# A change to a kernel

A Trainium2 kernel in raw Bass. Each change is traced through the code before it is run; then its result is given, and at the end why.

## The inputs

From the reference program:

~~~python
kernel_name = 'mk_conv_preact_d4_conv_nhwc64_r2_b68665'
~~~

The reference program's inputs, by name, type and shape:

~~~text
x: float32 [1, 256, 256, 32]
L0_conv_src_mask: int32 [1, 256]
L0_conv_norm_scale: float32 [32]
L0_conv_norm_bias: float32 [32]
L0_conv_Wl: float32 [32, 64]
L0_conv_bl: float32 [64]
L0_conv_Wr: float32 [32, 64]
L0_conv_br: float32 [64]
L0_conv_Wlg: float32 [32, 64]
L0_conv_blg: float32 [64]
L0_conv_Wrg: float32 [32, 64]
L0_conv_brg: float32 [64]
L0_conv_Wog: float32 [32, 64]
L0_conv_bog: float32 [64]
L0_conv_out_norm_scale: float32 [64]
L0_conv_out_norm_bias: float32 [64]
L0_conv_Wo: float32 [64, 32]
L0_conv_bo: float32 [32]
L1_conv_src_mask: int32 [1, 256]
L1_conv_norm_scale: float32 [32]
L1_conv_norm_bias: float32 [32]
L1_conv_Wl: float32 [32, 64]
L1_conv_bl: float32 [64]
L1_conv_Wr: float32 [32, 64]
L1_conv_br: float32 [64]
L1_conv_Wlg: float32 [32, 64]
L1_conv_blg: float32 [64]
L1_conv_Wrg: float32 [32, 64]
L1_conv_brg: float32 [64]
L1_conv_Wog: float32 [32, 64]
L1_conv_bog: float32 [64]
L1_conv_out_norm_scale: float32 [64]
L1_conv_out_norm_bias: float32 [64]
L1_conv_Wo: float32 [64, 32]
L1_conv_bo: float32 [32]
L2_conv_src_mask: int32 [1, 256]
L2_conv_norm_scale: float32 [32]
L2_conv_norm_bias: float32 [32]
L2_conv_Wl: float32 [32, 64]
L2_conv_bl: float32 [64]
L2_conv_Wr: float32 [32, 64]
L2_conv_br: float32 [64]
L2_conv_Wlg: float32 [32, 64]
L2_conv_blg: float32 [64]
L2_conv_Wrg: float32 [32, 64]
L2_conv_brg: float32 [64]
L2_conv_Wog: float32 [32, 64]
L2_conv_bog: float32 [64]
L2_conv_out_norm_scale: float32 [64]
L2_conv_out_norm_bias: float32 [64]
L2_conv_Wo: float32 [64, 32]
L2_conv_bo: float32 [32]
L3_conv_W_in: float32 [32, 128]
L3_conv_conv_w: float32 [64, 4]
L3_conv_conv_b: float32 [64]
L3_conv_W_x: float32 [64, 34]
L3_conv_W_dt: float32 [2, 64]
L3_conv_b_dt: float32 [64]
L3_conv_A_log: float32 [64, 16]
L3_conv_D_skip: float32 [64]
L3_conv_W_out: float32 [64, 32]
~~~

## The kernel

This version passes the check below. Parts that the changes do not touch are left out, as marked.

~~~python
from contextlib import ExitStack
import concourse.bass as bass
from concourse import mybir
P = 128
F32 = mybir.dt.float32
BF16 = mybir.dt.bfloat16
I32 = mybir.dt.int32
ALU = mybir.AluOpType
ACT = mybir.ActivationFunctionType
def mamba_layer(nc, shared, dt_dram, out):
    T, N = out.shape[2], out.shape[1]
    DM = 32
    D = 64
    TAPS = 4
    G = 4
    NG = N // G
    SUB = 2
# ... lines 18 to 20 left out
    DG = 8
    S = 2 * DG
# ... lines 23 to 25 left out
    LAG = 5
    AHEAD = 2
    DGS = (0, 4, 1, 5, 2, 6, 3, 7)
    POOL_U = (5, 10, 15)
    UB_RING = 2
    with ExitStack() as ctx:
        def sb(name, shape, dt=F32):
            return ctx.enter_context(nc.sbuf_tensor("m_" + name, shape, dt))
        def ps(name, shape, dt=F32):
            return ctx.enter_context(nc.psum_tensor("m_" + name, shape, dt))
# ... lines 36 to 51 stand in the diff
        dtx = [sb(f"dtx{i}", [P, W]) for i in range(2)]
        bs = [sb(f"bs{q}", [P, W]) for q in range(2)]
        cs = [sb(f"cs{q}", [P, W]) for q in range(2)]
        dtb = [sb(f"dtb{i}", [P, W]) for i in range(DTB_RING)]
        da = sb("da", [P, DA_RING, 2 * SUB, T])
        hs = sb("hs", [P, H_RING, W])
        ub = [sb(f"ub{i}", [P, W]) for i in range(UB_RING)]
        zeros = sb("zeros", [P, 2 * SUB])
        gated = sb("gated", [P, W])
        fin = sb("fin", [P, HALF])
# ... lines 62 to 114 stand in the diff
        (dt_spread, xg_ready, xg_first, dtx_ready,
         b_ready, da_ready, u_done, ub_ready, h_ready, hc_ready, hc_used,
         y_taken, y_gated, o_ready, fin_done, stored) = map(sem, names)
        misc_ready = [sem(f"misc_ready{i}") for i in range(2)]
        misc_used = [sem(f"misc_used{i}") for i in range(2)]
        dt_stored = [sem(f"dt_stored{i}") for i in range(2)]
        dtb_loaded = [sem(f"dtb_loaded{i}") for i in range(DTB_RING)]
# ... lines 122 to 205 left out
        with nc.Block() as block:
            @block.tensor
            def _(pe):
# ... lines 209 to 282 left out
                def steps(k, par, s, first, last):
                    if s == "drain":
                        late = range(S + 1 - LAG, S, 2)
# ... lines 286 to 327 left out
            def _(a):
# ... lines 329 to 336 left out
                def pre(k, par, op):
# ... lines 338 to 351 left out
                    elif op == "silu x":
                        for q in range(2):
                            a.wait_ge(misc_ready[q], use(k, "x") + 1)
                            nc.scalar.activation(act[par][:, half(q)], misc[q][:, :], ACT.Silu,
                                                 bias=conv_b).then_inc(misc_used[q], 1)
# ... lines 357 to 361 left out
                    elif op == "silu":
# ... lines 363 to 366 left out
                        for q in range(2):
                            a.wait_ge(misc_ready[q], use(k, "x") + 1)
                            nc.scalar.activation(act[par][:, half(q)], misc[q][:, :], ACT.Silu,
                                                 bias=conv_b).then_inc(misc_used[q], 1)
# ... lines 371 to 417 left out
                def decay(k, par, s, first):
# ... lines 419 to 430 left out
                    nc.scalar.activation(to[:, :, 1:T], rows, ACT.Exp, scale=a_neg[:, dg:dg + 1]).then_inc(da_ready, 1)
                def decays_of(s):
                    late = [s + 1] if (s + 1) % S in POOL_U else []
                    return late + ([s + AHEAD] if (s + AHEAD) % S not in POOL_U else [])
# ... lines 435 to 440 left out
                def post(k, par, op):
# ... lines 442 to 446 left out
                    nc.scalar.copy(fin[:, :], py[0 if k == CHUNKS - 1 else 1][:, :]).then_inc(fin_done, 1)
                schedule("scalar", pre, steps, post)
            @block.vector
            def _(v):
                def first_xg(q):
# ... lines 452 to 458 stand in the diff
                def first_dtx(q):
                    v.wait_ge(misc_used[q], use(0, "dt") + 1)
                    nc.vector.tensor_tensor(dtx[0][:, half(q)], dt[:, half(q)], act[0][:, half(q)], ALU.mult).then_inc(dtx_ready, 1)
                def pre(k, par, op):
                    if op in ("xg0", "xg1"):
                        first_xg(int(op[2]))
                    else:
                        first_dtx(int(op[3]))
                def steps(k, par, s, first, last):
                    g = S * k + s
                    q, dg = divmod(s, DG)
                    if dg == 0:
                        v.wait_ge(misc_used[0], use(k, f"bq{q}") + 1)
                        v.wait_ge(misc_used[1], use(k, f"bq{q}") + 1)
                    decays, products = da[:, s % DA_RING, :, :].rearrange("p r t -> p (r t)"), pb[s % 2][:, :]
                    if s in POOL_U:
                        j = pool_products(k, s)
                        v.wait_ge(ub_ready, j + 1)
                        decays, products = pb[s % 2][:, :], ub[j % UB_RING][:, :]
                    else:
                        j = dve_products(k, s)
                        v.wait_ge(b_ready, j + 1)
                        nc.vector.tensor_tensor(products, products, bs[q][:, :], ALU.mult).then_inc(u_done, 1)
                        v.wait_ge(u_done, j + 1)
                    v.wait_ge(da_ready, g + 1)
                    if not (first and s < H_RING):
                        v.wait_ge(hc_used, g - H_RING + 1)
                    nc.vector.tensor_tensor_scan(hs[:, g % H_RING, :], decays, products, 0.0, ALU.mult, ALU.add).then_inc(h_ready, 1)
                schedule("vector", pre, steps, None)
            @block.gpsimd
            def _(g_):
                def steps(k, par, s, first, last):
                    g = S * k + s
                    q, dg = divmod(s, DG)
                    if dg == 0:
                        g_.wait_ge(misc_used[0], use(k, f"cq{q}") + 1)
                        g_.wait_ge(misc_used[1], use(k, f"cq{q}") + 1)
                    g_.wait_ge(h_ready, g + 1)
                    nc.gpsimd.tensor_tensor(hs[:, g % H_RING, :], hs[:, g % H_RING, :], cs[q][:, :],
                                            ALU.mult).then_inc(hc_ready, 1)
                def gate(k, par, q):
                    g_.wait_ge(y_taken, 2 * k + q + 1)
                    g_.wait_ge(misc_used[q], use(k, "z") + 1)
                    nc.gpsimd.tensor_tensor(gated[:, half(q)], gated[:, half(q)], act[par][:, W + q * HALF:W + (q + 1) * HALF],
                                            ALU.mult).then_inc(y_gated, 1)
                def pre(k, par, op):
                    if op == "gate0":
                        return gate(k, par, 0)
                    if op[0] == "u":
                        j, q = pool_products(k, int(op[1:])), int(op[1:]) // DG
                        for n in range(2):
                            g_.wait_ge(misc_used[n], use(k, op) + 1)
                        nc.gpsimd.tensor_tensor(ub[j % UB_RING][:, :], ub[j % UB_RING][:, :], bs[q][:, :], ALU.mult).then_inc(ub_ready, 1)
                        return
                    q = int(op[3])
                    g_.wait_ge(misc_used[q], use(k, "dt") + 1)
                    nc.gpsimd.tensor_tensor(dtx[par][:, half(q)], dt[:, half(q)], act[par][:, half(q)], ALU.mult).then_inc(dtx_ready, 1)
                schedule("gpsimd", pre, steps, lambda k, par, op: gate(k, par, 1))
            @block.sync
            def _(sp):
                def steps(k, par, s, first, last):
                    g = S * k + s
                    q, i = divmod(s, DG)
                    if s == (2 if first else 0):
                        sp.wait_ge(dt_stored[par], stores_of(k, par))
                    if first and s < 2:
                        return
                    if not (first and s < DTB_RING):
                        sp.wait_ge(da_ready, g - DTB_RING + 1)
                    dg = DGS[i]
                    rows = dt_dram[par, q, DG * dg:DG * dg + DG, :, :].rearrange("d n c -> d (n c)")
                    sp.dma_start(dtb[s % DTB_RING][:, :],
                                 bass.AP(rows.tensor, rows.offset, [[0, P // DG], [W, DG], [1, W]])
                                 ).then_inc(dtb_loaded[s % DTB_RING], 16)
                def pre(k, par, op):
                    for q in range(2):
                        sp.wait_ge(misc_used[q], use(k, "dt") + 1)
                    if not early(k, 2):
                        sp.wait_ge(da_ready, S * (k - 1))
                    for n in range(2):
                        sp.dma_start(dt_dram[par, :, :, n, :].rearrange("q d c -> d q c"),
                                     dt[D * n:D * n + D, :].rearrange("d (q c) -> d q c", q=2)).then_inc(dt_stored[par], 16)
                def post(k, par, op):
                    sp.wait_ge(fin_done, k + 1)
                    for g in range(G):
                        sp.dma_start(out[:, SUB * k + g * NG:SUB * k + g * NG + SUB, :],
                                     fin[DM * g:DM * g + DM, :].rearrange("p (n t) -> p n t", n=SUB)).then_inc(stored, 16)
                schedule("sync", pre, steps, post)
                sp.wait_ge(stored, 16 * G * CHUNKS)
ROWS = COLS = 256
C = 32
HID = 64
# ... lines 551 to 554 left out
UNITS = 16
LAYERS = 3
# ... lines 557 to 559 left out
HC = 4
WIN_B = P - 2 * BAND
ROW_C = ROWS - 16
def triangle_layers(nc, w, scratch, x3, shared):
# ... lines 564 to 566 left out
    with ExitStack() as ctx:
        def sb(name, shape, dt=F32):
            return ctx.enter_context(nc.sbuf_tensor("t_" + name, shape, dt))
        def sem(name):
            return ctx.enter_context(nc.semaphore("t_" + name))
# ... lines 572 to 584 left out
        avg, center32, mean32, center64 = (sb(n, [P, P]) for n in ("avg", "center32", "mean32", "center64"))
# ... lines 586 to 593 left out
        stats = shared.stats
        bias, mean_var, group_dev, eps = (small[:, a:b] for a, b in ((0, 5), (5, 7), (7, 9), (9, 11)))
        gn_scale, gn_mean, norm_b = (small[:, i:i + 1] for i in (11, 12, 13))
        bank = [ctx.enter_context(nc.psum_tensor(f"t_bank{i}", [P, UNIT], F32)) for i in range(8)]
# ... lines 598 to 607 left out
        def x_unit(n):
            o = BAND + n * UNIT
            return xc[:, o:o + UNIT]
        def xn_unit(n):
            return xn[:, n * UNIT:(n + 1) * UNIT]
        def first_row(n, p):
            return P * (n // UNITS) + HID * p + 4 * (n % UNITS)
# ... lines 615 to 624 left out
        BLOCKS1 = [list(range(8 * b, 8 * b + 8)) for b in range(4)]
        BLOCKS3 = [list(range(a, b)) for a, b in ((0, 8), (8, 14), (14, 22), (22, 28), (28, 32))]
# ... lines 627 to 631 left out
        def plan():
# ... lines 633 to 650 left out
            at = 0
            for b, blk in enumerate(BLOCKS3):
                root = A3_STEP[blk[-1]] + (2 if blk[-1] < A3[-1] else 1)
                steps[root]["root3"].append(b)
                at = max(at, root)
                for n in blk[::2]:
                    steps[at + 1]["bc3"] += [n, n + 1]
                    at += 2 if at < 69 else 1
            per_step = [0] * 2 + [3] * 10 + [2]
            where = [s for k, s in zip(per_step, range(30, 43)) for _ in range(k)]
# ... lines 661 to 666 left out
        STEPS = plan()
        LOADS = [[] for _ in STEPS]
        for n in A3:
            LOADS[A3_STEP[n] - {14: 3, 15: 2}.get(n, 1)].append(n)
        tile_step = {t: s for s, st in enumerate(STEPS) for t in st["band"]}
        def band_bank(t):
            st = STEPS[tile_step[t]]
            j = st["band"].index(t)
            return ((1, 7, 0) if tile_step[t] >= LAST_C1 else (0, 7))[j] if tile_step[t] < A3_STEP[0] else (7, 2, 3)[j]
        def bc1_bank(n):
# ... lines 677 to 683 stand in the diff
            tiles, gates, late_gates, squares, blocks = 0, 0, 0, 0, 0
            release = {}
            last_tile, last_gate = {}, {}
            stores, loads = [0] * T_RING, [0] * T_RING
            win_loads, win_stores = [0] * W_RING, [0] * W_RING
# ... lines 689 to 692 left out
            def take_tile(key):
# ... lines 694 to 696 left out
                at[key] = slot
# ... lines 698 to 715 left out
            for l in range(LAYERS):
# ... lines 717 to 779 left out
                for q in range(TILES // 2):
                    slot = chunks % W_RING
                    chunks += 1
                    at[l, "chunk", q] = slot
# ... lines 784 to 788 left out
            return use, at, release
        use, at, release = numbering()
        last_chunk = TILES // 2 - 1
        full = [sem(f"full{i}") for i in range(8)]
        free = [sem(f"free{i}") for i in range(8)]
        tile_stored = [sem(f"tile_stored{i}") for i in range(T_RING)]
        tile_loaded = [sem(f"tile_loaded{i}") for i in range(T_RING)]
        win_loaded = [sem(f"win_loaded{i}") for i in range(W_RING)]
        win_stored = [sem(f"win_stored{i}") for i in range(W_RING)]
        x_loaded = [sem(f"x_loaded{i}") for i in range(4)]
# ... lines 799 to 808 stand in the diff
            (w_o, "w_o"), (vec32, "vec32"), (vec64, "vec64"), (mask_i, "mask_rows"), (mask_ki, "mask_cols"))
        ALL_W = 16 * len(layer_loads)
        L_STORES = LC_LOADS = 4
        CORNER_LOADS = 8
        def tile_free(eng, key):
# ... lines 814 to 817 left out
            if kind == "r":
                eng.wait_ge(tile_stored[at[before]], use[l, "stored", n, p])
            else:
                eng.wait_ge(full[2], use[l, "y1", n])
        X_GROUP = lambda n: 0 if n < 16 else 1 if n < 24 else 2 if n < 28 else 3
        def hand_over(eng, lo, hi, groups=range(COLS // HID), arrived=shared.x_in):
            for g in groups:
                eng.dma_start(shared.xm[C * g:C * g + C, lo:hi, :], x3[:, lo:hi, HID * g:HID * g + HID]
                              ).then_inc(arrived, 16)
        with nc.Block() as block:
            @block.sync
            def _(sp):
                for part in range(4):
                    o = 16 * COLS * part
                    sp.dma_start(xc[:, BAND + o:BAND + o + 16 * COLS], w["x_cm"][:, o:o + 16 * COLS]).then_inc(x_loaded[part], 16)
                def store_right(l, n):
                    for p in range(2):
                        sp.wait_ge(free[2 + p], use[l, "val", n, p])
# ... lines 836 to 838 left out
                def out_stored(l, q):
                    for slot in range(W_RING):
                        sp.wait_ge(win_stored[slot], use[l, "outs", q][slot])
# ... lines 842 to 870 left out
                def store_x(n):
                    sp.wait_ge(x_done, 2 * UNITS * (LAYERS - 1) + n + 1)
                    for g in range(4):
                        row = first_row(n, g // 2) + (g % 2 ^ n % 2)
                        sp.dma_start(x3[:, row:row + 3:2, :],
                                     x_unit(n)[C * g:C * g + C, :].rearrange("c (r k) -> c r k", r=2)).then_inc(x_stored[X_GROUP(n)], 16)
                for l in range(LAYERS):
                    if l > 0:
                        sp.wait_ge(full[3], use[l - 1, "y2", 2 * UNITS - 1])
                        sp.wait_ge(free[3], use[l - 1, "y2", 2 * UNITS - 1])
                    for dst, name in layer_loads:
                        sp.dma_start(dst[tuple(slice(None) for _ in dst.shape)], w[f"l{l}_{name}"]).then_inc(w_loaded, 16)
                    for s, st in enumerate(STEPS):
# ... lines 884 to 890 left out
                        if l == LAYERS - 1:
                            if s == 61:
                                t = TILES - 1
                                sp.wait_ge(full[band_bank(t)], use[l, "band", t])
                                for dst, name in shared.weights:
# ... lines 896 to 901 stand in the diff
            def _(pe):
                def wait_bank(b, key):
                    if use[key] > 1:
                        pe.wait_ge(free[b], use[key] - 1)
                def prepare(l):
                    pe.wait_ge(stat_done, 2 * l + 1)
                    wait_bank(0, (l, "mean"))
                    nc.tensor.matmul(bank[0][:, 0:1], avg[:, :], mean_var[:, 0:1], start=True, stop=True).then_inc(full[0], 1)
                    pe.wait_ge(stat_done, 2 * l + 2)
                    wait_bank(1, (l, "dev"))
                    nc.tensor.matmul(bank[1][:, 0:1], avg[:, :], group_dev[:, 1:2], start=True, stop=True).then_inc(full[1], 1)
# ... lines 913 to 915 left out
                def bias_columns(l):
                    pe.wait_ge(w_loaded, ALL_W * (l + 1))
                    wait_bank(3, (l, "bias"))
# ... lines 919 to 1012 left out
                for l in range(LAYERS):
                    prepare(l)
                    for s, st in enumerate(STEPS):
# ... lines 1016 to 1053 left out
                        for n in st["y1"]:
                            wait_bank(2, (l, "y1", n))
# ... lines 1056 to 1059 left out
                        for n in st["y1"]:
                            output(2, n, w_o, [tile[:, at[l, "v", n, p], :] for p in range(2)]).then_inc(full[2], 1)
                        for n in st["y2"]:
                            output(3, n, w_ob, [gate_slot(at[l, "open", n, p]) for p in range(2)]).then_inc(full[3], 1)
# ... lines 1064 to 1075 left out
                        for n in st["v1"]:
                            b, i = in_block1[n]
                            cg = 32 * (i % 4)
                            if i == 0:
                                first_square(l, "root1", b)
                            if n % 4 == 0:
                                pe.wait_ge(sq1_done, 2 * UNITS * l + n + 4)
                            nc.tensor.matmul(bank[6][cg:cg + 32, :], var1[:, i // 4, :], sq[:, at[l, "sq1", n] % SQ_RING, :],
# ... lines 1084 to 1089 stand in the diff
                    a.dma_start(dst[tuple(slice(None) for _ in dst.shape)], w[name]).then_inc(consts, 16)
                LOGS, SIGS = "natural_log_exp_and_others", "sigmoid_and_others"
                loaded_set = [None]
                def tables(name):
                    if loaded_set[0] != name:
                        a.preload_act_table_set(name)
                        loaded_set[0] = name
                def norm_root(l):
                    tables(LOGS)
                    a.wait_ge(full[1], use[l, "dev"])
                    if l == 0:
                        a.wait_ge(zeroed, 1)
                    nc.scalar.activation(gn_scale[:, :], bank[1][:, 0:1], ACT.Ln, bias=eps[:, 0:1]).then_inc(free[1], 1)
                    a.wait_ge(free[1], use[l, "dev"])
                    nc.scalar.activation(gn_scale[:, :], gn_scale[:, :], ACT.Exp, scale=-0.5).then_inc(gn_rs, 1)
                last_bc = {}
                for l in range(LAYERS):
                    for kind, bc, blocks, bc_bank in (("root1", "bc1", BLOCKS1, bc1_bank), ("root3", "bc3", BLOCKS3, bc3_bank)):
                        for b, blk in enumerate(blocks):
                            last_bc[use[l, kind, b][0]] = bc_bank(blk[-1]), use[l, bc, blk[-1]]
                def root(l, kind, b, rows):
# ... lines 1111 to 1116 left out
                    nc.scalar.activation(rstd[0:rows, k % 2, :], bank[6][0:rows, :], ACT.Ln, bias=eps[0:rows, 1:2]).then_inc(log_done, 1)
                    a.wait_ge(log_done, k)
                    nc.scalar.activation(rstd[0:rows, k % 2, :], rstd[0:rows, k % 2, :], ACT.Exp, scale=-0.5).then_inc(rstd_done, 1)
# ... lines 1120 to 1159 left out
                for l in range(LAYERS):
                    norm_root(l)
                    a.wait_ge(free[2], use[l, "shift"])
                    for st in STEPS:
# ... lines 1164 to 1167 left out
                        for n in st["a1"]:
                            a.wait_ge(full[n % 2], use[l, "c1", n])
                            if l > 0:
                                a.wait_ge(x_done, 2 * UNITS * (l - 1) + n + 1)
                            nc.scalar.activation(xn_unit(n), bank[n % 2][:, :], ACT.Identity, bias=norm_b[:, 0:1]).then_inc(free[n % 2], 1)
# ... lines 1173 to 1181 left out
                        for n in st["a3"]:
# ... lines 1183 to 1185 left out
                            for p in range(2):
                                q = at[l, "sq3", n, p]
# ... lines 1188 to 1190 left out
                        for n in st["y1"]:
# ... lines 1192 to 1196 left out
                        for n in st["gate1"]:
                            tables(SIGS)
                            for p in range(2):
                                key = (l, "sig", n, p)
                                a.wait_ge(full[4 + p], use[l, "gate", n, p])
                                gate_free(key)
                                nc.scalar.activation(gate[:, at[key], :], bank[4 + p][:, :], ACT.Sigmoid, bias=bias[:, 3:4]).then_inc(free[4 + p], 1)
# ... lines 1204 to 1215 stand in the diff
                nc.vector.memset(xc[:, BAND + 2 * HALFROWS * COLS:], 0.0)
                nc.vector.memset(eps[:, 0:1], 1e-5)
                nc.vector.memset(eps[:, 1:2], 1e-6).then_inc(zeroed, 1)
                for part in range(4):
                    v.wait_ge(x_loaded[part], 16)
                    for n in range(8 * part, 8 * part + 8):
                        m = nc.vector.bn_stats(stats[:, n, :], x_unit(n))
                m.then_inc(gn_mid, 1)
                def prepare(l):
                    v.wait_ge(gn_mid, l + 1)
                    nc.vector.bn_aggr(mean_var[:, :], stats[:, :, :]).then_inc(stat_done, 1)
                    v.wait_ge(full[0], use[l, "mean"])
                    v.wait_ge(stat_done, 2 * l + 1)
                    nc.vector.tensor_copy(gn_mean[:, :], bank[0][:, 0:1]).then_inc(gn_out, 1)
                    nc.vector.tensor_tensor(group_dev[:, 0:1], bank[0][:, 0:1], mean_var[:, 0:1], ALU.subtract).then_inc(free[0], 1)
                    v.wait_ge(free[0], use[l, "mean"])
                    nc.vector.scalar_tensor_tensor(group_dev[:, 1:2], group_dev[:, 0:1], group_dev[:, 0:1],
                                                   mean_var[:, 1:2], ALU.mult, ALU.add).then_inc(stat_done, 1)
                    v.wait_ge(consts, 16 * len(const_loads))
                    v.wait_ge(gn_rs, l + 1)
                    nc.vector.tensor_scalar(norm_w[:, :], center32[:, :], gn_scale[:, 0:1], None, ALU.mult).then_inc(gn_out, 1)
                    v.wait_ge(full[2], use[l, "shift"])
                    nc.vector.tensor_scalar(norm_b[:, :], bank[2][:, 0:1], -1.0, None, ALU.mult).then_inc(free[2], 1)
                def scale_weights(l):
                    v.wait_ge(w_loaded, ALL_W * (l + 1))
                    v.wait_ge(full[3], use[l, "bias"])
                    nc.vector.tensor_tensor(bias[:, :], bank[3][:, 0:5], vec64[:, 0:5], ALU.add).then_inc(free[3], 1)
                    v.wait_ge(free[3], use[l, "bias"])
# ... lines 1244 to 1247 left out
                    nc.vector.tensor_scalar(w_ob[:, :], w_o[:, :], vec64[:, 6:7], None, ALU.mult).then_inc(mask_done, 1)
                    v.wait_ge(mask_done, l + 1)
                    nc.vector.tensor_scalar(w_o[:, :], w_o[:, :], vec64[:, 5:6], None, ALU.mult).then_inc(w_scaled, 1)
                def left_side(l, part):
                    for w_ in range(2) if part == 1 else ():
                        v.wait_ge(lroot_done, 2 * l + w_ + 1)
                        nc.vector.tensor_tensor(xd[:, w_, :], xd[:, w_, :], sd[:, w_, :], ALU.mult).then_inc(lnorm_done, 1)
                    for p in range(2) if part in (2, 3) else ():
# ... lines 1256 to 1258 left out
                        for odd in range(2):
                            o = P // 2 * w_ + HALFROWS * odd + HALFROWS // 2 * p
                            pick = lambda t: t.rearrange("p (a b r) -> p a b r", b=2, r=2 * TAPS_B)[:, :, odd, :]
                            m = nc.vector.scalar_tensor_tensor(
                                left[:, o:o + HALFROWS // 2, :].rearrange("p (a r) d -> p a (r d)", r=2), pick(bank[2 + p][:, 0:DIAG]),
                                bias[:, 0:1], pick(sl[:, p, :]), ALU.add, ALU.mult)
# ... lines 1265 to 1270 left out
                    for again in range(2):
                        nc.vector.tensor_tensor(l4, l4, mask_rows[:, :, BAND:BAND + 1].to_broadcast(
                            [P, P, TAPS_B]), ALU.mult).then_inc(l_masked, 1)
                        v.wait_ge(l_masked, 3 * l + 1 + again)
                    nc.vector.tensor_tensor(l4, l4, mask_rows, ALU.mult).then_inc(l_masked, 1)
                def normalize(l, n):
# ... lines 1277 to 1282 stand in the diff
                    v.wait_ge(full[b], use[l, "band", t])
                    if j == 0 and use[l, "out", q] > 16:
                        v.wait_ge(win_stored[slot], use[l, "out", q] - 16)
                    nc.vector.tensor_tensor(vwin[:, slot, UNIT * j:UNIT * j + UNIT].rearrange("p (h k) -> p h k", k=COLS),
                                            bank[b][:, :].rearrange("p (h k) -> p h k", k=COLS),
                                            mask_k[:, :].unsqueeze(1).to_broadcast([P, 2, COLS]), ALU.mult).then_inc(free[b], 1)
                for l in range(LAYERS):
                    prepare(l)
                    for s, st in enumerate(STEPS):
                        for n in st["bc1"] if s >= LAST_C1 else ():
                            normalize(l, n)
                        for _ in st["weights"]:
                            scale_weights(l)
                        for part in st["left"]:
                            left_side(l, part)
                        for n in st["bc3"]:
                            b = bc3_bank(n)
# ... lines 1300 to 1305 stand in the diff
                                                           ALU.add, ALU.add).then_inc(free[3], 1)
                        split = 1
                        for t in st["band"][:split]:
                            band(l, t)
                        for n in st["a3"]:
                            for p in range(2):
                                slot = at[l, "v", n, p]
                                v.wait_ge(sq3_done, 4 * UNITS * l + 2 * n + p + 1)
                                v.wait_ge(free[4 + p], use[l, "og", n, p])
                                nc.vector.tensor_tensor(tile[:, slot, :], bank[p][:, :], gate_slot(at[l, "open", n, p]),
                                                        ALU.mult).then_inc(free[p], 1)
                        for n in st["val1"]:
                            for p in range(2):
# ... lines 1319 to 1321 left out
                                tile_free(v, key)
                                nc.vector.scalar_tensor_tensor(tile[:, at[key], :], bank[2 + p][:, :], bias[:, 1:2],
                                                               gate[:, at[l, "sig", n, p], :], ALU.add, ALU.mult).then_inc(free[2 + p], 1)
                        for n in st["bc1"] if s < LAST_C1 else ():
# ... lines 1326 to 1336 stand in the diff
                    for slot in range(T_RING):
                        if use[l, "stores", n][slot]:
                            g_.wait_ge(tile_stored[slot], use[l, "stores", n][slot])
                def load_window(l, q):
                    slot = at[l, "chunk", q]
                    if q == 0:
                        right_stored(l, UNITS - 1)
                    if q == 16:
                        right_stored(l, 2 * UNITS - 1)
                    if q >= W_RING:
                        t = 2 * (q - W_RING) + 1
                        g_.wait_ge(full[band_bank(t)], use[l, "band", t])
                    if q < 32:
                        w_, hc = divmod(q, 16)
                        row = w_ * WIN_B
                        g_.dma_start(rwin[:, slot, :], r_dram[row:row + P, HC * hc:HC * hc + HC, :].rearrange("j h k -> j (h k)")
# ... lines 1353 to 1357 left out
                def store_left(l):
                    g_.wait_ge(free[7], use[l, "lt", 2])
                    for w_ in range(2):
                        for odd in range(2):
                            o = HALFROWS * (2 * w_ + odd)
                            g_.dma_start(bass.AP(left_dram.tensor, left_dram.offset + (P * w_ + 4 * odd) * LEFT,
                                                 [[8 * LEFT, 16], [2 * LEFT, 2], [1, 2 * LEFT]]),
                                         left_t[o:o + HALFROWS, :, :, :].rearrange("p e d h -> p (e d h)")).then_inc(l_stored, 16)
                def load_left(l):
                    g_.wait_ge(l_stored, 16 * L_STORES * (l + 1))
# ... lines 1368 to 1381 left out
                def build_left(l, q):
                    slot = at[l, "chunk", q]
                    w_, hc = divmod(q, 16)
                    if q == 0:
                        g_.wait_ge(lc_loaded, 16 * LC_LOADS * (l + 1))
                        g_.wait_ge(consts, 16 * len(const_loads))
                    if q >= W_RING:
                        t = 2 * (q - W_RING) + 1
                        g_.wait_ge(full[band_bank(t)], use[l, "band", t])
                    if q == 32:
                        g_.wait_ge(corner_loaded, 16 * CORNER_LOADS * (l + 1))
                    if q < 32:
                        nc.gpsimd.tensor_tensor(lwin[:, slot, :].rearrange("p (h m c) -> p h m c", h=HC, c=TAPS_B),
                                                band_mask[:, :].rearrange("p (m c) -> p m c", c=TAPS_B).unsqueeze(1).to_broadcast(
                                                    [P, HC, 15, TAPS_B]),
                                                lc[:, w_, :, HC * hc:HC * hc + HC].rearrange("p c h -> p h c").unsqueeze(2).to_broadcast(
                                                    [P, HC, 15, TAPS_B]), ALU.mult).then_inc(l_built, 1)
                    else:
                        nc.gpsimd.tensor_tensor(lwin[:, slot, :].rearrange("p (e m) -> p e m", e=HC)[:, :, BAND:BAND + P].rearrange(
                                                    "p e (h i) -> p e h i", h=8),
                                                block_mask[:, :].rearrange("p (h i) -> p h i", h=8).unsqueeze(1).to_broadcast([P, HC, 8, 16]),
                                                corner[:, :, HC * (q - 32):HC * (q - 32) + HC].rearrange("p i e -> p e i").unsqueeze(2).to_broadcast(
                                                    [P, HC, 8, 16]), ALU.mult).then_inc(l_built, 1)
                for l in range(LAYERS):
                    for s, st in enumerate(STEPS):
                        for n in st["a1"]:
                            q = at[l, "sq1", n]
                            g_.wait_ge(free[n % 2], use[l, "c1", n])
                            if q >= SQ_RING:
                                g_.wait_ge(var_done, q - SQ_RING + 1)
                            nc.gpsimd.tensor_tensor(sq[:, q % SQ_RING, :], xn_unit(n), xn_unit(n), ALU.mult).then_inc(sq1_done, 1)
                        for n in st["bc3"]:
                            g_.wait_ge(free[bc3_bank(n)], use[l, "bc3", n])
                            nc.gpsimd.tensor_tensor(x_unit(n), x_unit(n), xn_unit(n), ALU.add).then_inc(x_done, 1)
                            if l == LAYERS - 1 and 18 <= n < 26:
                                if n == 18:
# ... lines 1418 to 1426 stand in the diff
                                build_left(l, t // 2)
                        if s == 16:
                            store_left(l)
                        if s == 19:
# ... lines 1431 to 1433 left out
def _layout(f):
    import numpy as np
    def zeros(*s):
        return np.zeros(s, np.float32)
    def two_blocks(t):
        r, c = t.shape
        b = zeros(2 * r, 2 * c)
# ... lines 1441 to 1484 left out
    W_in, conv_w, W_x = f["L3_conv_W_in"], f["L3_conv_conv_w"], f["L3_conv_W_x"]
    w_in, w_z, taps = zeros(P, P), zeros(P, P), zeros(P, 2, P)
# ... lines 1487 to 1494 left out
    wx_dt, w_dt, w_bc, w_out, w_skip = zeros(4, P), zeros(4, P), zeros(P, 2, P), zeros(P, 64), zeros(P, P)
    for n in range(2):
        wx_dt[2 * n:2 * n + 2, 64 * n:64 * n + 64] = W_x[:, 0:2].T
        w_dt[2 * n:2 * n + 2, 64 * n:64 * n + 64] = f["L3_conv_W_dt"]
        for b in range(2):
            w_bc[64 * n:64 * n + 64, b, :] = np.repeat(W_x[:, 2 + 16 * b:18 + 16 * b], 8, axis=1)
        w_out[64 * n:64 * n + 64, 32 * n:32 * n + 32] = f["L3_conv_W_out"]
    np.fill_diagonal(w_skip, np.tile(f["L3_conv_D_skip"], 2))
    a["wx_dt"], a["w_dt"], a["w_bc"], a["w_out"], a["w_skip"] = wx_dt, w_dt, w_bc, w_out, w_skip
    a["vecs"] = np.tile(np.stack([f["L3_conv_conv_b"], f["L3_conv_b_dt"]], 1), (2, 1))
    a["a_log"] = f["L3_conv_A_log"].reshape(8, 8, 16).transpose(2, 1, 0).reshape(P, 8)
    a["eye"] = np.eye(P, dtype=np.float32)
    spread = zeros(2, 8, 8, 8, 16, 8)
    for g in range(8):
        for d in range(8):
            spread[:, g, d, g, :, d] = 1
    a["spread"] = spread.reshape(P, 8, P)
    a["gather"] = spread[0].reshape(64, 8, P).transpose(2, 1, 0)[:, 0:4, 0:32]
    return {n: np.ascontiguousarray(t) for n, t in a.items()}
class Shared:
    def __init__(self, nc, ctx):
        self.big = ctx.enter_context(nc.sbuf_tensor("big", [P, ROWS * COLS // 4], F32))
        self.late = ctx.enter_context(nc.sbuf_tensor("late", [P, 3 * HC * COLS], F32))
# ... lines 1518 to 1524 stand in the diff
                                   ("w_skip", P, (P,)), ("vecs", P, (2,)), ("a_log", P, (8,)), ("spread", P, (8, P)),
                                   ("gather", P, (4, C)), ("eye", P, (P,))):
            size = shape[0] * (shape[1] if len(shape) > 1 else 1)
# ... lines 1528 to 1533 stand in the diff
        triangle_layers(nc, w, scratch, x3, shared)
        nc.all_engine_barrier()
        mamba_layer(nc, shared, dt_dram, out)
def kernel(**inputs):
# ... lines 1538 to 1544 left out
    left_dram = nc.dram_tensor("left_factor", (ROWS, 2 * TAPS_B, HID), F32, kind="Internal").ap()
    corner_dram = nc.dram_tensor("corner_out", (16, HID, COLS), F32, kind="Internal").ap()
    r_dram = nc.dram_tensor("right_factor", (ROWS, HID, COLS), F32, kind="Internal").ap()
    v_dram = nc.dram_tensor("band_out", (ROWS, HID, COLS), F32, kind="Internal").ap()
    x3 = nc.dram_tensor("x_layer3", (C, ROWS, COLS), F32, kind="Internal").ap()
    out = nc.dram_tensor("out_cm", (C, COLS, ROWS), F32, kind="ExternalOutput").ap()
# ... lines 1551 to 1554 left out
~~~

## The check

Each version is built for the chip and then run in the instruction-level simulator with its race detector on. The run must end, and the outputs must be finite and agree with the reference within bounds. A version can fail by a data race, a semaphore race, a deadlock, NaN or inf, wrong values, a read of memory that it has not written, or a refusal by the build. The simulator fills memory that was never written with NaN and refuses most reads of bytes that still belong to an earlier tile. The race detector takes semaphore waits and drains, with what follows from them, as order. Queue order serves between TensorE's matmuls and transposes, except in the row-tile case below; on another engine it does not order a compute instruction's write after an earlier compute instruction's read, whatever the distance. It also counts as data races, when nothing orders them, two engines on one PSUM bank and 32-partition quadrant, reads included; two matmuls from different row tiles of one tiling mode into one bank and quadrant; and two Pool instructions in which different Q7 cores both read or both write the same 16 partitions, the cores being counted from each operand's start partition. A wait on an engine's compute instruction covers its earlier compute instructions. Most reads of SBUF or PSUM bytes last written under another tensor's name are refused, padding included.

## Change 1, to the kernel above

~~~diff
--- before.py
+++ after.py
@@ -36,16 +36,10 @@
         def sem(name):
             return ctx.enter_context(nc.semaphore("m_" + name))
         xm = shared.xm
-        eps = sb("eps", [P, 1])
-        mean_var = sb("mean_var", [P, 2])
-        group_dev = sb("group_dev", [P, 2])
-        gn_scale = sb("gn_scale", [P, 1])
-        gn_bias = sb("gn_bias", [P, 1])
-        (avg, w_in, conv_w, w_z, wx_dt, w_dt, w_bc, w_out, w_skip, vecs, a_log, spread, gather, eye) = (t for t, _ in shared.weights)
-        w_conv = sb("w_conv", [P, TAPS // 2, P])
-        w_dt2 = sb("w_dt2", [P, P])
+        gn_scale, gn_bias, w_conv, w_dt2, a_neg = shared.gn_scale, shared.gn_bias, shared.w_conv, shared.w_dt2, shared.a_neg
+        w_z, w_bc, w_out, w_skip, vecs, spread, gather, eye = (
+            shared.by_name[n] for n in ("w_z", "w_bc", "w_out", "w_skip", "vecs", "spread", "gather", "eye"))
         conv_b, b_dt = (vecs[:, i:i + 1] for i in range(2))
-        a_neg = sb("a_neg", [P, DG])
         xg = [sb(f"xg{i}", [P, 2, SUB, TAPS - 1 + T]) for i in range(2)]
         act = [sb(f"act{i}", [P, 2 * W]) for i in range(2)]
         dt = sb("dt", [P, W])
@@ -62,53 +56,13 @@
         pb = [ps(f"pb{i}", [P, W]) for i in range(2)]
         misc = [ps(f"misc{i}", [P, HALF]) for i in range(2)]
         py = [ps(f"py{q}", [P, HALF]) for q in range(2)]
-        zeroed, stat_done, avg_done, gn_log, gn_ready = (
-            sem(n) for n in ("zeroed", "stat_done", "avg_done", "gn_log", "gn_ready"))
-        wdt_ready, wdt_copied, a_exp, a_ready = (sem(n) for n in ("wdt_ready", "wdt_copied", "a_exp", "a_ready"))
-        w_ready = shared.w_in
-        ALL_W = 16 * len(shared.weights)
         with nc.Block() as block:
-            @block.scalar
-            def _(a):
-                a.wait_ge(w_ready, ALL_W)
-                nc.scalar.activation(a_neg[:, :], a_log[:, :], ACT.Exp).then_inc(a_exp, 1)
-                a.wait_ge(avg_done, 2)
-                a.wait_ge(zeroed, 1)
-                nc.scalar.activation(gn_scale[:, :], misc[0][:, 1:2], ACT.Ln, bias=eps[:, 0:1]).then_inc(gn_log, 1)
-                a.wait_ge(gn_log, 1)
-                nc.scalar.activation(gn_scale[:, :], gn_scale[:, :], ACT.Exp, scale=-0.5).then_inc(gn_ready, 1)
-                a.wait_ge(wdt_ready, 1)
-                nc.scalar.copy(w_dt2[:, :], misc[1][:, 0:P]).then_inc(wdt_copied, 1)
-            @block.tensor
-            def _(pe):
-                pe.wait_ge(w_ready, ALL_W)
-                nc.tensor.matmul(misc[1][:, 0:P], wx_dt[:, :], w_dt[:, :], start=True, stop=True).then_inc(wdt_ready, 1)
-                pe.wait_ge(stat_done, 1)
-                nc.tensor.matmul(misc[0][:, 0:1], avg[:, :], mean_var[:, 0:1], start=True, stop=True).then_inc(avg_done, 1)
-                pe.wait_ge(stat_done, 2)
-                nc.tensor.matmul(misc[0][:, 1:2], avg[:, :], group_dev[:, 1:2], start=True, stop=True).then_inc(avg_done, 1)
             @block.vector
             def _(v):
-                nc.vector.memset(eps[:, :], 1e-5).then_inc(zeroed, 1)
                 for i in range(2):
                     nc.vector.memset(xg[i][:, :, :, 0:TAPS - 1], 0.0)
                 nc.vector.memset(da[:, :, :, 0:1], 0.0)
-                nc.vector.memset(zeros[:, :], 0.0).then_inc(zeroed, 1)
-                v.wait_ge(w_ready, ALL_W)
-                for t in range(TAPS // 2):
-                    nc.vector.tensor_tensor(w_conv[:, t, :], w_in[:, :], conv_w[:, t, :], ALU.mult)
-                v.wait_ge(a_exp, 1)
-                nc.vector.tensor_scalar(a_neg[:, :], a_neg[:, :], -1.0, None, ALU.mult).then_inc(a_ready, 1)
-                nc.vector.bn_aggr(mean_var[:, :], shared.stats[:, :, :]).then_inc(stat_done, 1)
-                v.wait_ge(avg_done, 1)
-                v.wait_ge(stat_done, 1)
-                nc.vector.tensor_tensor(group_dev[:, 0:1], misc[0][:, 0:1], mean_var[:, 0:1], ALU.subtract).then_inc(a_ready, 1)
-                v.wait_ge(a_ready, 2)
-                nc.vector.scalar_tensor_tensor(group_dev[:, 1:2], group_dev[:, 0:1], group_dev[:, 0:1],
-                                               mean_var[:, 1:2], ALU.mult, ALU.add).then_inc(stat_done, 1)
-                v.wait_ge(gn_ready, 1)
-                nc.vector.scalar_tensor_tensor(gn_bias[:, :], misc[0][:, 0:1], -1.0, gn_scale[:, :],
-                                               ALU.mult, ALU.mult).then_inc(gn_ready, 1)
+                nc.vector.memset(zeros[:, :], 0.0)
         names = ("dt_spread", "xg_ready", "xg_first", "dtx_ready",
                  "b_ready", "da_ready", "u_done", "ub_ready", "h_ready", "hc_ready", "hc_used",
                  "y_taken", "y_gated", "o_ready", "fin_done", "stored")
@@ -452,7 +406,6 @@
                     if q == 0:
                         v.wait_ge(shared.x_in, shared.X_LOADS)
                         v.wait_ge(shared.x_in_pool, shared.X_LOADS_POOL)
-                        v.wait_ge(gn_ready, 2)
                     rows = slice(2 * DM * q, 2 * DM * q + 2 * DM)
                     nc.vector.tensor_scalar(xg[0][P // 2:P, q, :, 1:1 + T], xm[rows, :, 0:SUB].rearrange("p t n -> p n t"),
                                             gn_scale[rows, 0:1], gn_bias[rows, 0:1], ALU.mult, ALU.add).then_inc(xg_first, 1)
@@ -677,7 +630,7 @@
             return (7, 0)[n % 2]
         LAST_C1 = 31
         def bc3_bank(n):
-            return (7, 3)[n % 2] if n < 28 else (7, 1, 4, 5)[n - 28]
+            return (7, 3)[n % 2] if n < 26 else (4, 5, 7, 0, 1, 4)[n - 26]
         def numbering():
             filled = [0] * 8
             use, at = {}, {}
@@ -799,10 +752,12 @@
         x_stored = [sem(f"x_stored{i}") for i in range(4)]
         names = ("consts", "zeroed", "w_loaded", "stat_done", "gn_rs", "gn_mid", "gn_out",
                  "w_scaled", "mask_done", "bias_done", "sq1_done", "sq3_done", "var_done", "log_done", "rstd_done", "x_done",
-                 "lroot_done", "lnorm_done", "l_masked", "l_stored", "lc_loaded", "corner_loaded", "l_built")
+                 "lroot_done", "lnorm_done", "l_masked", "l_stored", "lc_loaded", "corner_loaded", "l_built",
+                 "wdt_ready", "avg_done", "a_exp", "dev_done", "end_log", "end_root")
         (consts, zeroed, w_loaded, stat_done, gn_rs, gn_mid, gn_out,
          w_scaled, mask_done, bias_done, sq1_done, sq3_done, var_done, log_done, rstd_done, x_done,
-         lroot_done, lnorm_done, l_masked, l_stored, lc_loaded, corner_loaded, l_built) = map(sem, names)
+         lroot_done, lnorm_done, l_masked, l_stored, lc_loaded, corner_loaded, l_built,
+         wdt_ready, avg_done, a_exp, dev_done, end_log, end_root) = map(sem, names)
         const_loads = ((avg, "avg"), (center32, "center32"), (mean32, "mean32"), (center64, "center64"),
                        (ident, "ident"), (block_mask, "block_mask"), (band_mask, "band_mask"), (var1, "var1"), (var3, "var3"), (sel1, "sel1"), (sel3, "sel3"))
         layer_loads = tuple((mats[n], n) for n in TRI_W) + (
@@ -896,6 +851,9 @@
                                     sp.dma_start(dst[tuple(slice(None) for _ in dst.shape)], w[name]).then_inc(shared.w_in, 16)
                             for n in st["bc3"]:
                                 store_x(n)
+                sp.wait_ge(x_stored[2], 16 * 4 * 4)
+                hand_over(sp, first_row(24, 0), first_row(28, 0))
+                hand_over(sp, first_row(24, 1), first_row(28, 1))
                 sp.wait_ge(x_stored[3], 16 * 4 * 4)
                 hand_over(sp, first_row(28, 0), first_row(16, 1))
             @block.tensor
@@ -1084,6 +1042,15 @@
                                              start=(i < 4), stop=True, skip_group_check=True).then_inc(var_done, 1)
                         for t in st["band"][split:]:
                             band(l, t)
+                pe.wait_ge(shared.w_in, 16 * len(shared.weights))
+                pe.wait_ge(free[2], use[LAYERS - 1, "y1", 2 * UNITS - 1])
+                nc.tensor.matmul(bank[2][:, 0:P], shared.by_name["wx_dt"][:, :], shared.by_name["w_dt"][:, :],
+                                 start=True, stop=True).then_inc(wdt_ready, 1)
+                pe.wait_ge(log_done, LAYERS * (len(BLOCKS1) + len(BLOCKS3)))
+                pe.wait_ge(stat_done, 2 * LAYERS + 1)
+                nc.tensor.matmul(bank[6][:, 0:1], avg[:, :], mean_var[:, 0:1], start=True, stop=True).then_inc(avg_done, 1)
+                pe.wait_ge(stat_done, 2 * LAYERS + 2)
+                nc.tensor.matmul(bank[6][:, 1:2], avg[:, :], group_dev[:, 1:2], start=True, stop=True).then_inc(avg_done, 1)
             @block.scalar
             def _(a):
                 for dst, name in const_loads:
@@ -1204,12 +1171,21 @@
                         for n in st["y1"]:
                             if n + 1 >= LATE:
                                 take_y1(l, n)
-                a.wait_ge(x_stored[2], 16 * 4 * 4)
-                hand_over(a, first_row(24, 0), first_row(28, 0))
+                tables(LOGS)
+                a.wait_ge(shared.w_in, 16 * len(shared.weights))
+                nc.scalar.activation(shared.a_neg, shared.by_name["a_log"][:, :], ACT.Exp).then_inc(a_exp, 1)
+                a.wait_ge(wdt_ready, 1)
+                nc.scalar.copy(shared.w_dt2, bank[2][:, 0:P])
                 a.wait_ge(x_stored[1], 16 * 4 * 8)
+                hand_over(a, P, first_row(24, 0))
+                a.wait_ge(x_done, 2 * UNITS * (LAYERS - 1) + 28)
                 hand_over(a, first_row(16, 1), first_row(24, 1))
+                a.wait_ge(avg_done, 2)
+                nc.scalar.activation(shared.gn_scale, bank[6][:, 1:2], ACT.Ln, bias=eps[:, 0:1]).then_inc(end_log, 1)
+                a.wait_ge(end_log, 1)
+                nc.scalar.activation(shared.gn_scale, shared.gn_scale, ACT.Exp, scale=-0.5).then_inc(end_root, 1)
                 a.wait_ge(x_stored[3], 16 * 4 * 4)
-                hand_over(a, first_row(24, 1), ROWS)
+                hand_over(a, first_row(28, 1), ROWS)
             @block.vector
             def _(v):
                 nc.vector.memset(xc[:, 0:BAND], 0.0)
@@ -1277,6 +1253,11 @@
                     b = bc1_bank(n)
                     v.wait_ge(full[b], use[l, "bc1", n])
                     nc.vector.tensor_tensor(xn_unit(n), xn_unit(n), bank[b][:, :], ALU.mult).then_inc(free[b], 1)
+                def unit_stats(l, n):
+                    v.wait_ge(x_done, 2 * UNITS * l + n + 1)
+                    m = nc.vector.bn_stats(stats[:, n, :], x_unit(n))
+                    if n == 2 * UNITS - 1:
+                        m.then_inc(gn_mid, 1)
                 def band(l, t):
                     q, j = divmod(t, 2)
                     b, slot = band_bank(t), at[l, "chunk", q]
@@ -1300,6 +1281,8 @@
                             v.wait_ge(full[b], use[l, "bc3", n])
                             v.wait_ge(free[2], use[l, "y1", n])
                             nc.vector.tensor_tensor(xn_unit(n), xn_unit(n), bank[b][:, :], ALU.mult).then_inc(free[b], 1)
+                        for n in STEPS[s - 1]["bc3"] if s else ():
+                            unit_stats(l, n)
                         for n in st["y2"]:
                             v.wait_ge(full[3], use[l, "y2", n])
                             nc.vector.scalar_tensor_tensor(x_unit(n), bank[3][:, :], vec32[:, 2:3], x_unit(n),
@@ -1326,11 +1309,24 @@
                             normalize(l, n)
                         for t in st["band"][split:]:
                             band(l, t)
-                        for n in (STEPS[s - 1]["bc3"] if s else []) + (st["bc3"] if s == len(STEPS) - 1 else []):
-                            v.wait_ge(x_done, 2 * UNITS * l + n + 1)
-                            m = nc.vector.bn_stats(stats[:, n, :], x_unit(n))
-                            if n == 2 * UNITS - 1:
-                                m.then_inc(gn_mid, 1)
+                    for n in STEPS[-1]["bc3"]:
+                        unit_stats(l, n)
+                v.wait_ge(shared.w_in, 16 * len(shared.weights))
+                late_w = shared.by_name
+                for t in range(2):
+                    nc.vector.tensor_tensor(shared.w_conv[:, t, :], late_w["w_in"][:, :], late_w["conv_w"][:, t, :], ALU.mult)
+                v.wait_ge(a_exp, 1)
+                nc.vector.tensor_scalar(shared.a_neg, shared.a_neg, -1.0, None, ALU.mult)
+                v.wait_ge(gn_mid, LAYERS + 1)
+                nc.vector.bn_aggr(mean_var[:, :], stats[:, :, :]).then_inc(stat_done, 1)
+                v.wait_ge(avg_done, 1)
+                v.wait_ge(stat_done, 2 * LAYERS + 1)
+                nc.vector.tensor_tensor(group_dev[:, 0:1], bank[6][:, 0:1], mean_var[:, 0:1], ALU.subtract).then_inc(dev_done, 1)
+                v.wait_ge(dev_done, 1)
+                nc.vector.scalar_tensor_tensor(group_dev[:, 1:2], group_dev[:, 0:1], group_dev[:, 0:1],
+                                               mean_var[:, 1:2], ALU.mult, ALU.add).then_inc(stat_done, 1)
+                v.wait_ge(end_root, 1)
+                nc.vector.scalar_tensor_tensor(shared.gn_bias, bank[6][:, 0:1], -1.0, shared.gn_scale, ALU.mult, ALU.mult)
             @block.gpsimd
             def _(g_):
                 def right_stored(l, n):
@@ -1418,9 +1414,6 @@
                                     g_.wait_ge(x_stored[0], 16 * 4 * UNITS)
                                 half_, g = divmod(n - 18, 4)
                                 hand_over(g_, HID * half_, HID * half_ + HID, (g,), shared.x_in_pool)
-                            if l == LAYERS - 1 and n in (26, 27):
-                                g_.wait_ge(x_stored[1], 16 * 4 * 8)
-                                hand_over(g_, P, first_row(24, 0), (2 * n - 52, 2 * n - 51), shared.x_in_pool)
                         for t in STEPS[s + 2]["band"] if s + 2 < len(STEPS) else ():
                             if t % 2 == 0:
                                 load_window(l, t // 2)
@@ -1518,7 +1511,7 @@
         self.stats = ctx.enter_context(nc.sbuf_tensor("stats", [P, 2 * UNITS, 6], F32))
         self.xm = self.big[:, :].rearrange("p (t n) -> p t n", t=ROWS)
         self.x_in, self.x_in_pool, self.w_in = (ctx.enter_context(nc.semaphore(n)) for n in ("x_in", "x_in_pool", "w_in"))
-        self.X_LOADS, self.X_LOADS_POOL = 16 * 4 * (1 + 3), 16 * 4 * (2 + 1)
+        self.X_LOADS, self.X_LOADS_POOL = 16 * 4 * (3 + 3), 16 * 4 * 2
         self.weights, at = [], 0
         for name, parts, shape in (("avg", P, (P,)), ("w_in", P, (P,)), ("conv_w", P, (2, P)), ("w_z", P, (P,)),
                                    ("wx_dt", 4, (P,)), ("w_dt", 4, (P,)), ("w_bc", P, (2, P)), ("w_out", P, (2 * C,)),
@@ -1528,6 +1521,11 @@
             t = self.late[0:parts, at:at + size]
             self.weights.append((t if len(shape) == 1 else t.rearrange("p (a b) -> p a b", a=shape[0]), name))
             at += size
+        self.by_name = {name: t for t, name in self.weights}
+        self.w_conv = self.late[:, at:at + 2 * P].rearrange("p (t m) -> p t m", t=2)
+        self.w_dt2 = self.late[:, at + 2 * P:at + 3 * P]
+        self.a_neg = self.late[:, at + 3 * P:at + 3 * P + 8]
+        self.gn_scale, self.gn_bias = (self.late[:, at + 3 * P + 8 + i:at + 3 * P + 9 + i] for i in range(2))
 def layers(nc, w, scratch, x3, dt_dram, out):
     with ExitStack() as ctx:
         shared = Shared(nc, ctx)
~~~

### Trace

1. The diff in order.
 - Mamba prologue: local `eps`, `mean_var`, `group_dev`, `gn_scale`, `gn_bias`, `w_conv`, `w_dt2`, `a_neg` become `shared` views; the setup code on three engines goes, leaving DVE memsets.
 - `first_xg` loses the `gn_ready` wait.
 - `bc3_bank`: units 26..31 move to banks 4, 5, 7, 0, 1, 4.
 - Six semaphores are added.
 - SP gains two hand-overs; PE gains a tail on banks 2 and 6; ACT gains a tail and altered hand-overs.
 - DVE: `unit_stats` moves before `y2`, and a tail is added.
 - Pool loses the hand-overs for 26 and 27; the load totals change.
 - `Shared` gains `by_name` and five views of `late`.

2. Space in `late`: its width is 3*4*256 = 3072 floats. Weights: avg 128, w_in 256, conv_w 512, w_z 640, wx_dt 768, w_dt 896, w_bc 1152, w_out 1216, w_skip 1344, vecs 1346, a_log 1354, spread 2378, gather 2506, eye 2634. `w_conv` takes 2634..2890, `w_dt2` to 3018, `a_neg` to 3026, the two gn columns to 3028. It fits, without overlap.

3. Are those bytes still in use when written? The weights enter `late` after `sp.wait_ge(full[band_bank(t)], use[l, "band", t])` for the last tile. ACT's and DVE's first new writes follow `wait_ge(shared.w_in, 16 * len(shared.weights))`, so the old band operand has been consumed. `w_dt2` follows `wdt_ready`, whose matmul itself waits on `w_in`. The new views are written and read through `late`. Which triangle buffer shares it is left out, but the ordering chain matches the weight DMAs'.

4. Hand-over rows. `first_row`: (24,0)=160, (28,0)=176, (16,1)=192, (24,1)=224, (28,1)=240. Pool moves 0..128; ACT 128..160, 192..224, 240..256; SP 160..176, 224..240, 176..192. The union is 0..256 with no overlap. On `x_in`, 3+3 calls of 4 DMAs give 384 = `16 * 4 * (3 + 3)`; on the pool semaphore, two full halves give 128 = `16 * 4 * 2`.

5. Are the DRAM source rows stored? Units 16..23 write 128..159 and 192..223, covered by `x_stored[1]` at 512. Units 24..27 write 160..175 and 224..239, covered by `x_stored[2]` at 256. Units 28..31 write the remaining 176..191 and 240..255, covered by `x_stored[3]`. Each hand-over follows its own group's wait.

6. Is the destination free? `xm` is `big`, 64 columns a row. If `xn` lies there, as its equal size suggests, eight rows are one 512-column unit.
 - ACT's rows 128..160 hit units 16..19: `x_stored[1]` implies `x_done` through 24.
 - Rows 192..224 hit units 24..27, which that wait does not cover; the added `a.wait_ge(x_done, 2 * UNITS * (LAYERS - 1) + 28)` does.
 - SP's rows 224..240 hit units 28 and 29, while `x_stored[2]` speaks only of 24..27. Could the DMA overwrite them early? The call stands after SP's loop, where `store_x(n)` has waited for `x_done` through unit 31. This closes the suspicion.
 - Rows 240..256 follow the last group.

7. Bank 2: PE waits `free[2]` at the last `y1`, then fills columns 0..127. Bands use bank 2 only up to the last tile, already complete through `w_in`. ACT copies after `wdt_ready`. K=4 from partitions 0..3, output 128 partitions, fp32: legal.

8. Bank 6: each layer has 4+5 roots, each incrementing `log_done` once, so 27 means the last Ln has read the bank. `prepare` adds two to `stat_done` per layer, giving 6 before the tail; `bn_aggr` makes 7, the variance step 8. PE writes column 0 after 7, DVE reads it after `avg_done` 1, and PE writes column 1 only after 8. That second write cannot collide with the DVE read: `dev_done` precedes the instruction that makes 8. ACT reads after `avg_done` 2; DVE's final read follows `end_root`, hence ACT's Ln. The second `start=True` clears bits, not data, by the Trainium skill's PSUM page, so the mean stays.

9. Same-engine hazards. `a_neg`: ACT Exp, `a_exp`, then DVE negation. `gn_scale`: `end_log` separates Ln and Exp. `bn_aggr` waits `gn_mid` 4: one initial increment plus three layers. `group_dev` has `dev_done` between its two instructions. Triangle `avg` is loaded from the same `w["avg"]`, and `eps[:, 0:1]` is 1e-5, so the values match. DVE has one PSUM tensor input in each new instruction.

10. Moved `unit_stats`: could statistics be taken before `y2` updates the unit? Pool's add waits only for the normalise release and `y2` does not wait for `x_done`; the normalise stands ahead of `y2` within a DVE step, so a unit's `y2` must already lie in an earlier step for the starting version to be ordered. The statistics wait for `x_done`. Units of the last step are handled after the step loop inside the layer loop, before the next `prepare`.
 Deadlock: DVE in step s needs Pool's adds of s-1. Pool's preceding window work for step s waits on tile t-5; with at most three tiles in a step, that tile is earlier. No cycle appears.

11. Banks of `bc3`: `use` must count fills in PE order. Banks 4 and 5 also hold `og`. Block 22..27 has its root after `A3_STEP[27]`, and 26, 27 are its third pair, so they come several steps later. PE's per-fill `free[b]` wait orders increments from ACT and DVE. `last_bc` takes `bc3_bank(27)` = 5 through the same function. The numbering body is left out, so its agreement is not directly shown.

12. Tail waits: ACT needs `w_in`, then `wdt_ready` (PE, needing ACT's earlier `y1` release), then stores, then `avg_done`; DVE needs `a_exp`, already issued. No wait looks backward into a blocked engine. Unsignalled final writes are followed by the block end and `nc.all_engine_barrier()`, which also replaces `gn_ready`.

13. Riskiest new access: SP's hand-over of rows 224..240 onto units 28 and 29, closed by `store_x`'s `x_done` waits. Remaining doubt lies in the unseen numbering of banks 4 and 5. The forecast is a pass.

Verdict before the run: it passes the check (chance of passing: 82 in 100).

### Result

The version passed the check. It also gave the right result on a Trainium2 chip.

## Why change 1 passed

A near version failed with a data race:

~~~text
RaceCondition: Single-core race (core 0)
WRITE(big) without proper synchronization with prior op READ(big) which is Pool instruction #452, but this WRITE is only synchronized with Pool instructions through #450. The current op is SDMA packets on HWDGE queue of Activation (qActDynamicHW) engines 0,1,2,3,4,5,6,7,8,9,10,11,12,13,14,15 (#15 on engine 0).
Prior Instruction I-14125 :  PL TensorTensor wait:S[t_free4]>=206 out=[dt.float32@t_xc_set+13316:[[16392, 128], [1, 512]]] in=[dt.float32@t_xc_set+13316:[[16392, 128], [1, 512]], dt.float32@big_set+13312:[[16384, 128], [1, 512]]] op=AluOpType.add  update:S[t_x_done]++1
[cut]
~~~

From that version to this one:

~~~diff
--- before.py
+++ after.py
@@ -1179,4 +1179,5 @@
                 a.wait_ge(x_stored[1], 16 * 4 * 8)
                 hand_over(a, P, first_row(24, 0))
+                a.wait_ge(x_done, 2 * UNITS * (LAYERS - 1) + 28)
                 hand_over(a, first_row(16, 1), first_row(24, 1))
                 a.wait_ge(avg_done, 2)
~~~

The easiest place to break is ACT's `hand_over(a, first_row(16, 1), first_row(24, 1))`. It writes rows 192 to 224 of `shared.xm`, a view of `big` with 64 floats per row: floats 12288 to 14336, or units 24 to 27 of 512 floats.

The preceding wait, `a.wait_ge(x_stored[1], 16 * 4 * 8)`, covers the stores of units 16 to 23. Those make the DRAM source rows 192 to 223 ready, but say nothing about the last readers of the destination.

The near version lacks only `a.wait_ge(x_done, 2 * UNITS * (LAYERS - 1) + 28)`. Its message names a Pool add reading `big` from offset 13312, which is 26 * 512, hence unit 26. That add waits on `t_free4`, matching `bc3_bank(26)` = 4, and increments `t_x_done`. The unsynchronised write is on ACT's HWDGE queue, and of ACT's printed hand-overs (rows 128 to 160, 192 to 224 and 240 to 256) only this one covers unit 26; the printed part of the message does not give the write's range.

The wait asks for 64 + 28 = 92, reached when unit 27's add finishes, so it covers all four units. The deciding rule comes from the message and the code: a DMA overwriting `big` must be ordered after Pool's reads of those bytes, separately from its source being ready.

The trace in hindsight. The forecast was right. Step 6 decided it: it mapped rows 192..224 to units 24..27 and closed them with the `x_done` wait. Its "If `xn` lies there" was a guess, since confirmed by the message's `big` operand.

Two false steps. Step 1: "units 26..31 move" is wrong for unit 28, in bank 7 before and after. The same step wrongly lists `eps`, `mean_var` and `group_dev` among the tensors that become `shared` views: those three are dropped, the triangle part's own views of the same names serve instead, and only the other five become views of `late`. Step 9: "one PSUM tensor input in each new instruction" should be at most one; the `w_conv` products read none.

Step 13 ranked SP's rows 224..240 riskiest; the near run shows ACT's rows 192..224 instead.

Steps 3, 10 and 11 rested on left-out lines: who shares `late`, `W_RING` behind "t-5", the order of `y2`, and the numbering. The pass settles those doubts for the simulator run; the correct chip result is reported separately.

To carry over. When a DMA hand-over into a reused buffer is moved or regrouped, map its destination rows to the old tenant's units and check a wait on those units' last readers, apart from the wait that makes the source ready.
